# A change to a kernel

A Trainium2 kernel in Tile for eight cores. Each change is traced through the code before it is run; then its result is given, and at the end why.

## The inputs

From the reference program:

~~~python
kernel_name = 'mk_flamingo_gated_d1_seqx_r4_f5d297'
~~~

The reference program's inputs, by name, type and shape, before any split over the cores:

~~~text
x: bfloat16 [4, 512, 512]
ctx_512: bfloat16 [4, 512, 128]
g_xattn: bfloat16 [1]
g_ffn: bfloat16 [1]
L0_xattn_W: bfloat16 [1, 256]
L0_xattn_b: bfloat16 [1]
L0_ffn_w1: bfloat16 [1408, 512]
L0_ffn_w2: bfloat16 [1408, 512]
L0_ffn_w3: bfloat16 [512, 1408]
~~~

## The kernel

This version passes the check below.

~~~python
from concourse import bass, mybir
from concourse.replica_groups import get_cc_xor_peer_info
ACT = mybir.ActivationFunctionType
OP = mybir.AluOpType
AX = mybir.AxisListType
BF = mybir.dt.bfloat16
F32 = mybir.dt.float32
F16 = mybir.dt.float16
I16 = mybir.dt.int16
P = 128
D = 512
H = 1408
NJ = 11
NW = 1408 * 512
MAGIC = 1536.0
def input_shard_spec():
    return {
        "x": (("core_a", "core_b"), "hbm", None),
        "ctx_512": (("core_a", "core_b"), None, None),
    }
def kernel(tc, ins, outs):
    nc = tc.nc
    V, S, G, T, SP = nc.vector, nc.scalar, nc.gpsimd, nc.tensor, nc.sync
    out = outs[0]
    out_rows = out.rearrange("b s d -> (b s) d")
    groups = [list(range(8))]
    units = [(0, 2), (2, 4), (4, 6), (6, 8), (8, 10), (10, 11)]
    cgroups = [(0, 4), (4, 8), (8, 11)]
    from contextlib import ExitStack
    with ExitStack() as es:
        sb = es.enter_context(tc.sbuf_pool(name="sb", bufs=1))
        ps = es.enter_context(tc.psum_pool(name="ps", bufs=1))
        def st(shape, dt, name):
            return sb.tile(shape, dt, name=name)
        xb = st([P, 2, D], BF, "xb")
        xv = ins["x"][0].rearrange("(t p) d -> p t d", p=P)
        SP.dma_start(out=xb[:, 0, :], in_=xv[:, 0, :])
        ctxn = st([P, 4, P], BF, "ctxn")
        S.dma_start(out=ctxn[:], in_=ins["ctx_512"][0].rearrange("(q p) c -> p q c", p=P))
        pid = G.partition_id()
        ctxo = st([P, 2, P], BF, "ctxo")
        G.dma_start(
            out=ctxo[:],
            in_=ins["ctx_512"][0, bass.ds((pid % 2) * 256, 256), :].rearrange("(q p) c -> p q c", p=P),
        )
        wsh = st([P, 3, 704], BF, "wsh")
        for i, nm in enumerate(("L0_ffn_w1", "L0_ffn_w2", "L0_ffn_w3")):
            flat = ins[nm].rearrange("a b -> (a b)")
            G.dma_start(
                out=wsh[:, i, :],
                in_=flat[bass.ds(pid * (NW // 8), NW // 8)].rearrange("(p f) -> p f", p=P),
            )
        wcol = st([P, 2], BF, "wcol")
        S.dma_start(out=wcol[:, 0:1], in_=ins["L0_xattn_W"][0, 0:P].rearrange("(p o) -> p o", o=1))
        S.dma_start(out=wcol[:, 1:2], in_=ins["L0_xattn_W"][0, P : 2 * P].rearrange("(p o) -> p o", o=1))
        gsb = st([P, 3], BF, "gsb")
        for i, nm in enumerate(("g_xattn", "g_ffn", "L0_xattn_b")):
            S.dma_start(out=gsb[:, i : i + 1], in_=ins[nm].rearrange("(a o) -> a o", a=1).partition_broadcast(P))
        SP.dma_start(out=xb[:, 1, :], in_=xv[:, 1, :])
        w1n = st([P, NJ, D], BF, "w1n")
        w2n = st([P, NJ, D], BF, "w2n")
        w3n = st([P, 4, H], BF, "w3n")
        w1v = ins["L0_ffn_w1"].rearrange("(j p) d -> p j d", p=P)
        w2v = ins["L0_ffn_w2"].rearrange("(j p) d -> p j d", p=P)
        w3v = ins["L0_ffn_w3"].rearrange("(c p) h -> p c h", p=P)
        for a, b in cgroups:
            SP.dma_start(out=w1n[:, a:b, :], in_=w1v[:, a:b, :])
            SP.dma_start(out=w2n[:, a:b, :], in_=w2v[:, a:b, :])
        for c in range(0, 4, 2):
            SP.dma_start(out=w3n[:, c : c + 2, :], in_=w3v[:, c : c + 2, :])
        ones = st([P, P], F32, "ones")
        V.memset(ones[:], 1.0)
        nhalf = st([P, 1], F32, "nhalf")
        V.memset(nhalf[:], -0.5)
        idb = st([P, P], BF, "idb")
        onesb = st([P, P], BF, "onesb")
        V.memset(onesb[:], 1.0)
        G.affine_select(idb[:], onesb[:], pattern=[[1, P]], compare_op=OP.is_equal, fill=0.0, base=0, channel_multiplier=-1)
        idh = st([P, P], F16, "idh")
        V.tensor_copy(idh[:], idb[:])
        wsum = st([P, 3], F32, "wsum")
        for i in range(3):
            V.tensor_reduce(wsum[:, i : i + 1], wsh[:, i, :], axis=AX.X, op=OP.add, apply_absolute_value=True)
        pt = ps.tile([P, 512], F32, name="sm", tag="sm")
        T.matmul(pt[0:1, 0:3], ones[:, 0:1], wsum[:], start=True, stop=True)
        part = st([1, 4], F32, "part")
        V.memset(part[:], 0.0)
        V.tensor_copy(part[:, 0:3], pt[0:1, 0:3])
        every = st([1, 8, 4], F32, "every")
        recv = st([P, 14, D], BF, "recv")
        with tc.collective(replica_groups=groups, shared_outs=[every[:]], sems=1) as cc:
            inc = cc.remote_dma_broadcast_einops(every[:], part[:], remote_sem=cc.sems[0], repeat="R p f -> S p R f")
            cc.wait_inc(cc.sems[0], inc, acquire=[every[:]])
        pb = ps.tile([P, 512], F32, name="sm", tag="sm")
        T.matmul(pb[:, 0:32], ones[0:1, :], every[:].rearrange("p r f -> p (r f)"), start=True, stop=True)
        wm = st([P, 4], F32, "wm")
        V.tensor_reduce(wm[:], pb[:, 0:32].rearrange("p (r f) -> p f r", r=8), axis=AX.X, op=OP.add)
        V.tensor_scalar(wm[:], wm[:], 1.0 / NW, 1e-5, op0=OP.mult, op1=OP.max)
        ws = st([P, 4], F32, "ws")
        V.reciprocal(ws[:], wm[:])
        tg = st([P, 2], F32, "tg")
        S.activation(tg[:], gsb[:, 0:2], ACT.Tanh)
        k3 = st([P, 1], F32, "k3")
        V.tensor_scalar(k3[:], tg[:, 0:1], 0.3, None, op0=OP.mult)
        k4 = st([P, 1], F32, "k4")
        V.tensor_scalar(k4[:], tg[:, 0:1], 0.4, None, op0=OP.mult)
        ct = ps.tile([P, 1024], BF, name="tp", tag="tp", bufs=2)
        for q in range(4):
            T.transpose(ct[:, q * P : (q + 1) * P], ctxn[:, q, :], idb[:])
        for q in range(2):
            T.transpose(ct[:, (4 + q) * P : (5 + q) * P], ctxo[:, q, :], idb[:])
        ctT = st([P, 6 * P], BF, "ctT")
        V.tensor_copy(ctT[:], ct[:, 0 : 6 * P])
        wjb = st([P, P], BF, "wjb")
        V.tensor_scalar(wjb[:], onesb[:], wcol[:, 1:2], None, op0=OP.mult)
        sib = st([P, 2], F32, "sib")
        psi = ps.tile([P, 512], F32, name="sm", tag="sm")
        for t in range(2):
            T.matmul(psi[:, t : t + 1], ctT[:, (4 + t) * P : (5 + t) * P], wcol[:, 0:1], start=True, stop=True)
        V.tensor_scalar(sib[:], psi[:, 0:2], gsb[:, 2:3], 0.5, op0=OP.add, op1=OP.mult)
        psj = ps.tile([P, 512], F32, name="o", tag="o")
        T.matmul(psj[:], wjb[:], ctT[:, 0:512], start=True, stop=True)
        th = st([P, 2, D], F32, "th")
        thm = st([P, 2], F32, "thm")
        for t in range(2):
            S.activation(th[:, t, :], psj[:], ACT.Tanh, bias=sib[:, t : t + 1], scale=0.5, accum_out=thm[:, t : t + 1])
        V.tensor_scalar(thm[:], thm[:], 1.0 / D, None, op0=OP.mult)
        c = st([P, 2, D], F32, "c")
        xq = st([P, 2, D], F16, "xq")
        xT = st([P, 2, 4, P], BF, "xT")
        stt = st([P, 2, 6], F32, "stt")
        mv = st([P, 2, 2], F32, "mv")
        rr = st([P, 2], F32, "rr")
        xc = st([P, 2, D], F32, "xc")
        sc_ = st([P, 2, D], F32, "sc_")
        mx = st([P, 2], F32, "mx")
        isx = st([P, 2], F32, "isx")
        ss = st([P, 2], F32, "ss")
        junk = st([P, D], F32, "junk")
        s12 = st([P, 2, 2], F32, "s12")
        fl2 = st([P, 2], F32, "fl2")
        kk = st([P, 2], F32, "kk")
        for t in range(2):
            c1 = slice(t, t + 1)
            V.bn_stats(stt[:, t, :], xb[:, t, :])
            V.bn_aggr(mv[:, t, :], stt[:, t, :])
            V.tensor_scalar(rr[:, c1], mv[:, t, 1:2], 1e-5, None, op0=OP.add)
            G.tensor_tensor(rr[:, c1], rr[:, c1], nhalf[:], op=OP.pow)
            V.tensor_scalar(sc_[:, t, :], th[:, t, :], thm[:, c1], k3[:], op0=OP.subtract, op1=OP.mult)
            V.tensor_scalar(xc[:, t, :], xb[:, t, :], mv[:, t, 0:1], None, op0=OP.subtract)
            V.tensor_scalar(rr[:, c1], rr[:, c1], k4[:], 1.0, op0=OP.mult, op1=OP.add)
            V.scalar_tensor_tensor(c[:, t, :], xc[:, t, :], rr[:, c1], sc_[:, t, :], op0=OP.mult, op1=OP.add)
            V.tensor_reduce(mx[:, c1], c[:, t, :], axis=AX.X, op=OP.max, apply_absolute_value=True)
            V.tensor_scalar(mx[:, c1], mx[:, c1], 3.1622777e-11, 1.0 / 127.0, op0=OP.max, op1=OP.mult)
            V.reciprocal(isx[:, c1], mx[:, c1])
            V.tensor_scalar(xq[:, t, :], c[:, t, :], isx[:, c1], MAGIC, op0=OP.mult, op1=OP.add)
            tp = ps.tile([P, 1024], F16, name="tp", tag="tp", bufs=2)
            for k in range(4):
                T.transpose(tp[:, k * P : (k + 1) * P], xq[:, t, k * P : (k + 1) * P], idh[:])
            V.tensor_scalar(xT[:, t].rearrange("p k m -> p (k m)"), tp[:, 0:512], MAGIC, None, op0=OP.subtract)
            S.activation(junk[:], c[:, t, :], ACT.Square, accum_out=ss[:, c1])
            V.tensor_scalar(ss[:, c1], ss[:, c1], (1.0 + 1e-6) / D, 1e-11, op0=OP.mult, op1=OP.add)
            G.tensor_tensor(ss[:, c1], ss[:, c1], nhalf[:], op=OP.pow)
            V.tensor_scalar(ss[:, c1], ss[:, c1], mx[:, c1], None, op0=OP.mult)
            V.tensor_scalar(s12[:, t, :], wm[:, 0:2], ss[:, c1], None, op0=OP.mult)
            V.reciprocal(fl2[:, c1], s12[:, t, 1:2])
            V.tensor_scalar(fl2[:, c1], fl2[:, c1], 1e-8, None, op0=OP.mult)
            V.tensor_scalar(kk[:, c1], thm[:, c1], 1.0, k3[:], op0=OP.add, op1=OP.mult)
            V.tensor_scalar(kk[:, c1], kk[:, c1], mv[:, t, 0:1], None, op0=OP.add)
        w1T = st([P, NJ, 4, P], BF, "w1T")
        w2T = st([P, NJ, 4, P], BF, "w2T")
        w3T = st([P, NJ, D], BF, "w3T")
        wi = es.enter_context(tc.sbuf_pool(name="wi", bufs=3))
        cnt = [0]
        def quant_unit(tp, n, dst, scale_ap):
            q = wi.tile([P, 1024], I16, name="q", tag="q")
            if cnt[0] % 2 == 0:
                S.activation(q[:, 0:n], tp[:, 0:n], ACT.Copy, scale=scale_ap)
            else:
                V.tensor_scalar(q[:, 0:n], tp[:, 0:n], scale_ap, None, op0=OP.mult)
            cnt[0] += 1
            V.tensor_scalar(dst, q[:, 0:n], 1.0, -1.0, op0=OP.min, op1=OP.max)
        def w12_unit(wn, wT, i, u):
            a, b = u
            tp = ps.tile([P, 1024], BF, name="tp", tag="tp", bufs=2)
            for j in range(a, b):
                for k in range(4):
                    o = ((j - a) * 4 + k) * P
                    T.transpose(tp[:, o : o + P], wn[:, j, k * P : (k + 1) * P], idb[:])
            n = (b - a) * 512
            quant_unit(tp, n, wT[:, a:b].rearrange("p j k m -> p (j k m)"), ws[:, i : i + 1])
        def w3_unit(u):
            a, b = u
            tp = ps.tile([P, 1024], BF, name="tp", tag="tp", bufs=2)
            for j in range(a, b):
                for k in range(4):
                    o = ((j - a) * 4 + k) * P
                    T.transpose(tp[:, o : o + P], w3n[:, k, j * P : (j + 1) * P], idb[:])
            n = (b - a) * 512
            quant_unit(tp, n, w3T[:, a:b].rearrange("p j m -> p (j m)"), ws[:, 2:3])
        av = st([P, 2, H], F32, "av")
        amx = st([P, 2, 3], F32, "amx")
        asq = st([P, 2, 3], F32, "asq")
        junk2 = st([P, 512], F32, "junk2")
        gt = es.enter_context(tc.sbuf_pool(name="gt", bufs=2))
        def stage1(t, gi):
            a, b = cgroups[gi]
            n = (b - a) * P
            pg = ps.tile([P, 512], F32, name="pg", tag="pg", bufs=2)
            pu = ps.tile([P, 512], F32, name="pu", tag="pu", bufs=2)
            for k in range(4):
                T.matmul(pg[:, 0:n], xT[:, t, k, :], w1T[:, a:b, k, :], start=(k == 0), stop=(k == 3))
            for k in range(4):
                T.matmul(pu[:, 0:n], xT[:, t, k, :], w2T[:, a:b, k, :], start=(k == 0), stop=(k == 3))
            gate = gt.tile([P, 512], F32, name="gate", tag="gate")
            S.activation(gate[:, 0:n], pg[:, 0:n], ACT.Silu, scale=s12[:, t, 0:1])
            asl = av[:, t, a * P : b * P]
            V.tensor_tensor(asl, pu[:, 0:n], gate[:, 0:n], op=OP.mult)
            V.tensor_reduce(amx[:, t, gi : gi + 1], asl, axis=AX.X, op=OP.max, apply_absolute_value=True)
            S.activation(junk2[:, 0:n], asl, ACT.Square, accum_out=asq[:, t, gi : gi + 1])
        for gi in range(3):
            for u in units[gi * 2 : gi * 2 + 2]:
                w12_unit(w1n, w1T, 0, u)
                w12_unit(w2n, w2T, 1, u)
            stage1(0, gi)
        for gi in range(3):
            stage1(1, gi)
        for u in units:
            w3_unit(u)
        am = st([P, 2], F32, "am")
        ia = st([P, 2], F32, "ia")
        sa = st([P, 2], F32, "sa")
        yy = st([P, 2], F32, "yy")
        aq = st([P, 2, H], F16, "aq")
        aT = st([P, 2, NJ, P], BF, "aT")
        ob = st([P, 2, D], BF, "ob")
        s22 = st([P, 2], F32, "s22")
        def mid(t):
            c1 = slice(t, t + 1)
            V.tensor_reduce(am[:, c1], amx[:, t, :], axis=AX.X, op=OP.max)
            V.tensor_scalar(am[:, c1], am[:, c1], fl2[:, c1], 1.0 / 127.0, op0=OP.max, op1=OP.mult)
            V.reciprocal(ia[:, c1], am[:, c1])
            for a, b in cgroups:
                sl = slice(a * P, b * P)
                V.tensor_scalar(aq[:, t, sl], av[:, t, sl], ia[:, c1], MAGIC, op0=OP.mult, op1=OP.add)
                tp = ps.tile([P, 1024], F16, name="tp", tag="tp", bufs=2)
                for j in range(a, b):
                    T.transpose(tp[:, (j - a) * P : (j - a + 1) * P], aq[:, t, j * P : (j + 1) * P], idh[:])
                n = (b - a) * P
                V.tensor_scalar(aT[:, t, a:b].rearrange("p j m -> p (j m)"), tp[:, 0:n], MAGIC, None, op0=OP.subtract)
            V.tensor_reduce(sa[:, c1], asq[:, t, :], axis=AX.X, op=OP.add)
            V.tensor_tensor(s22[:, c1], s12[:, t, 1:2], s12[:, t, 1:2], op=OP.mult)
            V.tensor_scalar(sa[:, c1], sa[:, c1], s22[:, c1], 1.0 / H, op0=OP.mult, op1=OP.mult)
            V.tensor_scalar(sa[:, c1], sa[:, c1], 1e-6, None, op0=OP.add)
            G.tensor_tensor(sa[:, c1], sa[:, c1], nhalf[:], op=OP.pow)
            V.tensor_scalar(yy[:, c1], am[:, c1], s12[:, t, 1:2], wm[:, 2:3], op0=OP.mult, op1=OP.mult)
            V.tensor_scalar(yy[:, c1], yy[:, c1], sa[:, c1], tg[:, 1:2], op0=OP.mult, op1=OP.mult)
            G.tensor_scalar(c[:, t, :], c[:, t, :], kk[:, c1], None, op0=OP.add)
        def stage3(t):
            c1 = slice(t, t + 1)
            po = ps.tile([P, 512], F32, name="o", tag="o")
            for j in range(NJ):
                T.matmul(po[:], aT[:, t, j, :], w3T[:, j, :], start=(j == 0), stop=(j == NJ - 1))
            V.scalar_tensor_tensor(ob[:, t, :], po[:], yy[:, c1], c[:, t, :], op0=OP.mult, op1=OP.add)
        mid(0)
        stage3(0)
        mid(1)
        stage3(1)
        with tc.collective(replica_groups=groups, shared_outs=[recv[:]], sems=2) as cc:
            for arm in tc.SwitchCoreId([mybir.EngineType.Pool, mybir.EngineType.SP], n=256):
                me = arm.logical % 8
                if me != 0:
                    peer = get_cc_xor_peer_info(arm.logical, me, node_id_4=arm.node_id_4)
                    for t in range(2):
                        cc.remote_dma(
                            recv[:, t * 7 + me - 1, :], ob[:, t, :], remote_sem=cc.sems[t],
                            pid=peer.peer_pid, routing_id=peer.peer_routing_id, dma_engine_mask=peer.peer_dma_mask,
                        )
                else:
                    cc.wait_entry_barrier(synchronizes=[])
                    total = 0
                    for r in range(1, 8):
                        back = get_cc_xor_peer_info(arm.logical + r, r, node_id_4=arm.node_id_4)
                        total += bin(back.peer_dma_mask).count("1")
                    for t in range(2):
                        SP.dma_start(out=out_rows[t * P : (t + 1) * P, :], in_=ob[:, t, :])
                        cc.wait_inc(cc.sems[t], total, acquire=[recv[:, t * 7 : t * 7 + 7, :]])
                        dst = out_rows.rearrange("(r h p) d -> p r h d", r=8, h=2)
                        SP.dma_start(out=dst[:, 1:8, t, :], in_=recv[:, t * 7 : t * 7 + 7, :])
~~~

## The check

Each version is built for the chip and then run in the instruction-level simulator with its race detector on. The run must end, and the outputs must be finite and agree with the reference within bounds. A version can fail by a data race, a semaphore race, a deadlock, NaN or inf, wrong values, a read of memory that it has not written, or a refusal by the build. The simulator fills memory that was never written with NaN and refuses most reads of bytes that still belong to an earlier tile. Tile gives a tile its slot at its first write; tiles of one tag take their slots in the order in which the code first writes them, while other ready work may be reordered; a deadlock over slots is found when the kernel is built. The race detector takes semaphore waits and drains, with what follows from them, as order. Queue order serves between TensorE's matmuls and transposes, except in the row-tile case below; on another engine it does not order a compute instruction's write after an earlier compute instruction's read, whatever the distance. It also counts as data races, when nothing orders them, two engines on one PSUM bank and 32-partition quadrant, reads included; two matmuls from different row tiles of one tiling mode into one bank and quadrant; and two Pool instructions in which different Q7 cores both read or both write the same 16 partitions, the cores being counted from each operand's start partition. A wait on an engine's compute instruction covers its earlier compute instructions. Most reads of SBUF or PSUM bytes last written under another tensor's name are refused, padding included.

## Change 1, to the kernel above

~~~diff
--- before.py
+++ after.py
@@ -17,6 +17,7 @@
     return {
         "x": (("core_a", "core_b"), "hbm", None),
         "ctx_512": (("core_a", "core_b"), None, None),
+        "L0_ffn_w3": (("core_a", "core_b", "hbm"), None),
     }
 def kernel(tc, ins, outs):
     nc = tc.nc
@@ -32,99 +33,102 @@
         ps = es.enter_context(tc.psum_pool(name="ps", bufs=1))
         def st(shape, dt, name):
             return sb.tile(shape, dt, name=name)
+        def dep(frm, to):
+            tc.add_manual_dep(
+                frm.ins, to.ins.name,
+                mybir.DependencyInfo(mybir.DependencyClass.Sync, mybir.DependencyReason.DATA), reason="order",
+            )
         xb = st([P, 2, D], BF, "xb")
         xv = ins["x"][0].rearrange("(t p) d -> p t d", p=P)
-        SP.dma_start(out=xb[:, 0, :], in_=xv[:, 0, :])
         ctxn = st([P, 4, P], BF, "ctxn")
+        w3n = st([64, H], BF, "w3n")
+        wsh = st([P, 2, 704], BF, "wsh")
+        S.dma_start(out=xb[:, 0, :], in_=xv[:, 0, :])
+        SP.dma_start(out=w3n[:], in_=ins["L0_ffn_w3"][:, :])
         S.dma_start(out=ctxn[:], in_=ins["ctx_512"][0].rearrange("(q p) c -> p q c", p=P))
-        pid = G.partition_id()
-        ctxo = st([P, 2, P], BF, "ctxo")
-        G.dma_start(
-            out=ctxo[:],
-            in_=ins["ctx_512"][0, bass.ds((pid % 2) * 256, 256), :].rearrange("(q p) c -> p q c", p=P),
-        )
-        wsh = st([P, 3, 704], BF, "wsh")
-        for i, nm in enumerate(("L0_ffn_w1", "L0_ffn_w2", "L0_ffn_w3")):
+        pidS = SP.partition_id()
+        for i, nm in enumerate(("L0_ffn_w1", "L0_ffn_w2")):
             flat = ins[nm].rearrange("a b -> (a b)")
-            G.dma_start(
+            SP.dma_start(
                 out=wsh[:, i, :],
-                in_=flat[bass.ds(pid * (NW // 8), NW // 8)].rearrange("(p f) -> p f", p=P),
+                in_=flat[bass.ds(pidS * (NW // 8), NW // 8)].rearrange("(p f) -> p f", p=P),
             )
+        S.dma_start(out=xb[:, 1, :], in_=xv[:, 1, :])
         wcol = st([P, 2], BF, "wcol")
-        S.dma_start(out=wcol[:, 0:1], in_=ins["L0_xattn_W"][0, 0:P].rearrange("(p o) -> p o", o=1))
-        S.dma_start(out=wcol[:, 1:2], in_=ins["L0_xattn_W"][0, P : 2 * P].rearrange("(p o) -> p o", o=1))
+        G.dma_start(out=wcol[:], in_=ins["L0_xattn_W"][0].rearrange("(c p) -> p c", p=P))
         gsb = st([P, 3], BF, "gsb")
-        for i, nm in enumerate(("g_xattn", "g_ffn", "L0_xattn_b")):
-            S.dma_start(out=gsb[:, i : i + 1], in_=ins[nm].rearrange("(a o) -> a o", a=1).partition_broadcast(P))
-        SP.dma_start(out=xb[:, 1, :], in_=xv[:, 1, :])
+        for i, nm in enumerate(("L0_xattn_b", "g_xattn", "g_ffn")):
+            G.dma_start(out=gsb[:, i : i + 1], in_=ins[nm].rearrange("(a o) -> a o", a=1).partition_broadcast(P))
         w1n = st([P, NJ, D], BF, "w1n")
         w2n = st([P, NJ, D], BF, "w2n")
-        w3n = st([P, 4, H], BF, "w3n")
         w1v = ins["L0_ffn_w1"].rearrange("(j p) d -> p j d", p=P)
         w2v = ins["L0_ffn_w2"].rearrange("(j p) d -> p j d", p=P)
-        w3v = ins["L0_ffn_w3"].rearrange("(c p) h -> p c h", p=P)
-        for a, b in cgroups:
-            SP.dma_start(out=w1n[:, a:b, :], in_=w1v[:, a:b, :])
-            SP.dma_start(out=w2n[:, a:b, :], in_=w2v[:, a:b, :])
-        for c in range(0, 4, 2):
-            SP.dma_start(out=w3n[:, c : c + 2, :], in_=w3v[:, c : c + 2, :])
+        chunks = []
+        for a, b in units:
+            for wn, wv in ((w1n, w1v), (w2n, w2v)):
+                d = SP.dma_start(out=wn[:, a:b, :], in_=wv[:, a:b, :])
+                if len(chunks) >= 3:
+                    dep(d, chunks[-3])
+                chunks.append(d)
+        onesb = st([P, 512], BF, "onesb")
+        V.memset(onesb[:], 1.0)
+        idb = st([P, P], BF, "idb")
+        G.affine_select(idb[:], onesb[:, 0:P], pattern=[[1, P]], compare_op=OP.is_equal, fill=0.0, base=0, channel_multiplier=-1)
+        warm = st([P, 2], F32, "warm")
+        S.activation(warm[:, 0:1], onesb[:, 0:1], ACT.Silu)
         ones = st([P, P], F32, "ones")
         V.memset(ones[:], 1.0)
         nhalf = st([P, 1], F32, "nhalf")
         V.memset(nhalf[:], -0.5)
-        idb = st([P, P], BF, "idb")
-        onesb = st([P, P], BF, "onesb")
-        V.memset(onesb[:], 1.0)
-        G.affine_select(idb[:], onesb[:], pattern=[[1, P]], compare_op=OP.is_equal, fill=0.0, base=0, channel_multiplier=-1)
         idh = st([P, P], F16, "idh")
-        V.tensor_copy(idh[:], idb[:])
         wsum = st([P, 3], F32, "wsum")
-        for i in range(3):
-            V.tensor_reduce(wsum[:, i : i + 1], wsh[:, i, :], axis=AX.X, op=OP.add, apply_absolute_value=True)
-        pt = ps.tile([P, 512], F32, name="sm", tag="sm")
-        T.matmul(pt[0:1, 0:3], ones[:, 0:1], wsum[:], start=True, stop=True)
+        V.memset(wsum[:], 0.0)
         part = st([1, 4], F32, "part")
         V.memset(part[:], 0.0)
-        V.tensor_copy(part[:, 0:3], pt[0:1, 0:3])
+        pw = ps.tile([P, 512], F32, name="o", tag="o")
+        for i in range(7):
+            T.matmul(pw[:], onesb[:, 0:P], onesb[:], start=True, stop=True)
+        V.tensor_copy(idh[:], idb[:])
         every = st([1, 8, 4], F32, "every")
+        w3all = st([P, 8, NJ, 64], BF, "w3all")
         recv = st([P, 14, D], BF, "recv")
-        with tc.collective(replica_groups=groups, shared_outs=[every[:]], sems=1) as cc:
-            inc = cc.remote_dma_broadcast_einops(every[:], part[:], remote_sem=cc.sems[0], repeat="R p f -> S p R f")
-            cc.wait_inc(cc.sems[0], inc, acquire=[every[:]])
-        pb = ps.tile([P, 512], F32, name="sm", tag="sm")
-        T.matmul(pb[:, 0:32], ones[0:1, :], every[:].rearrange("p r f -> p (r f)"), start=True, stop=True)
-        wm = st([P, 4], F32, "wm")
-        V.tensor_reduce(wm[:], pb[:, 0:32].rearrange("p (r f) -> p f r", r=8), axis=AX.X, op=OP.add)
-        V.tensor_scalar(wm[:], wm[:], 1.0 / NW, 1e-5, op0=OP.mult, op1=OP.max)
-        ws = st([P, 4], F32, "ws")
-        V.reciprocal(ws[:], wm[:])
+        cc = es.enter_context(
+            tc.collective(replica_groups=groups, shared_outs=[every[:], w3all[:], recv[:]], sems=4)
+        )
+        pidT = T.partition_id()
+        ct = ps.tile([P, 1024], BF, name="tp", tag="tp", bufs=3)
+        for q in range(4):
+            T.transpose(ct[:, q * P : (q + 1) * P], ctxn[:, q, :], idb[:])
+        ctT = st([P, 4 * P], BF, "ctT")
+        V.tensor_copy(ctT[:], ct[:, 0 : 4 * P])
+        wjb = st([P, P], BF, "wjb")
+        V.tensor_scalar(wjb[:], onesb[:, 0:P], wcol[:, 1:2], None, op0=OP.mult)
+        sib = st([P, 2], F32, "sib")
+        psi = ps.tile([P, 512], F32, name="sm", tag="sm")
+        for t in range(2):
+            T.matmul(
+                psi[:, t : t + 1], ctT[:, bass.ds((pidT % 2) * 256 + t * P, P)], wcol[:, 0:1], start=True, stop=True
+            )
+        V.tensor_scalar(sib[:], psi[:, 0:2], gsb[:, 0:1], 0.5, op0=OP.add, op1=OP.mult)
+        psj = ps.tile([P, 512], F32, name="o", tag="o")
+        T.matmul(psj[:], wjb[:], ctT[:], start=True, stop=True)
         tg = st([P, 2], F32, "tg")
-        S.activation(tg[:], gsb[:, 0:2], ACT.Tanh)
+        S.activation(tg[:], gsb[:, 1:3], ACT.Tanh)
         k3 = st([P, 1], F32, "k3")
         V.tensor_scalar(k3[:], tg[:, 0:1], 0.3, None, op0=OP.mult)
         k4 = st([P, 1], F32, "k4")
         V.tensor_scalar(k4[:], tg[:, 0:1], 0.4, None, op0=OP.mult)
-        ct = ps.tile([P, 1024], BF, name="tp", tag="tp", bufs=2)
-        for q in range(4):
-            T.transpose(ct[:, q * P : (q + 1) * P], ctxn[:, q, :], idb[:])
-        for q in range(2):
-            T.transpose(ct[:, (4 + q) * P : (5 + q) * P], ctxo[:, q, :], idb[:])
-        ctT = st([P, 6 * P], BF, "ctT")
-        V.tensor_copy(ctT[:], ct[:, 0 : 6 * P])
-        wjb = st([P, P], BF, "wjb")
-        V.tensor_scalar(wjb[:], onesb[:], wcol[:, 1:2], None, op0=OP.mult)
-        sib = st([P, 2], F32, "sib")
-        psi = ps.tile([P, 512], F32, name="sm", tag="sm")
-        for t in range(2):
-            T.matmul(psi[:, t : t + 1], ctT[:, (4 + t) * P : (5 + t) * P], wcol[:, 0:1], start=True, stop=True)
-        V.tensor_scalar(sib[:], psi[:, 0:2], gsb[:, 2:3], 0.5, op0=OP.add, op1=OP.mult)
-        psj = ps.tile([P, 512], F32, name="o", tag="o")
-        T.matmul(psj[:], wjb[:], ctT[:, 0:512], start=True, stop=True)
         th = st([P, 2, D], F32, "th")
         thm = st([P, 2], F32, "thm")
-        for t in range(2):
-            S.activation(th[:, t, :], psj[:], ACT.Tanh, bias=sib[:, t : t + 1], scale=0.5, accum_out=thm[:, t : t + 1])
-        V.tensor_scalar(thm[:], thm[:], 1.0 / D, None, op0=OP.mult)
+        wjunk = st([64, H], BF, "wjunk")
+        S.activation(wjunk[:], w3n[:], ACT.Abs, accum_out=wsum[0:64, 2:3])
+        for i in range(2):
+            V.tensor_reduce(wsum[:, i : i + 1], wsh[:, i, :], axis=AX.X, op=OP.add, apply_absolute_value=True)
+        pt = ps.tile([P, 512], F32, name="sm", tag="sm")
+        T.matmul(pt[0:1, 0:3], ones[:, 0:1], wsum[:], start=True, stop=True)
+        V.tensor_copy(part[:, 0:3], pt[0:1, 0:3])
+        inc = cc.remote_dma_broadcast_einops(every[:], part[:], remote_sem=cc.sems[0], repeat="R p f -> S p R f")
+        cc.wait_inc(cc.sems[0], inc, acquire=[every[:]])
         c = st([P, 2, D], F32, "c")
         xq = st([P, 2, D], F16, "xq")
         xT = st([P, 2, 4, P], BF, "xT")
@@ -136,68 +140,84 @@
         mx = st([P, 2], F32, "mx")
         isx = st([P, 2], F32, "isx")
         ss = st([P, 2], F32, "ss")
+        nk = st([P, 2], F32, "nk")
         junk = st([P, D], F32, "junk")
         s12 = st([P, 2, 2], F32, "s12")
         fl2 = st([P, 2], F32, "fl2")
         kk = st([P, 2], F32, "kk")
-        for t in range(2):
+        wm = st([P, 4], F32, "wm")
+        ws = st([P, 4], F32, "ws")
+        def stats(t):
             c1 = slice(t, t + 1)
             V.bn_stats(stt[:, t, :], xb[:, t, :])
             V.bn_aggr(mv[:, t, :], stt[:, t, :])
             V.tensor_scalar(rr[:, c1], mv[:, t, 1:2], 1e-5, None, op0=OP.add)
             G.tensor_tensor(rr[:, c1], rr[:, c1], nhalf[:], op=OP.pow)
-            V.tensor_scalar(sc_[:, t, :], th[:, t, :], thm[:, c1], k3[:], op0=OP.subtract, op1=OP.mult)
-            V.tensor_scalar(xc[:, t, :], xb[:, t, :], mv[:, t, 0:1], None, op0=OP.subtract)
             V.tensor_scalar(rr[:, c1], rr[:, c1], k4[:], 1.0, op0=OP.mult, op1=OP.add)
-            V.scalar_tensor_tensor(c[:, t, :], xc[:, t, :], rr[:, c1], sc_[:, t, :], op0=OP.mult, op1=OP.add)
+            V.tensor_scalar(nk[:, c1], mv[:, t, 0:1], -1.0, rr[:, c1], op0=OP.mult, op1=OP.mult)
+            G.tensor_scalar(xc[:, t, :], xb[:, t, :], rr[:, c1], nk[:, c1], op0=OP.mult, op1=OP.add)
+        def xchain(t):
+            c1 = slice(t, t + 1)
+            S.activation(th[:, t, :], psj[:], ACT.Tanh, bias=sib[:, t : t + 1], scale=0.5, accum_out=thm[:, t : t + 1])
+            V.tensor_scalar(thm[:, c1], thm[:, c1], 1.0 / D, k3[:], op0=OP.mult, op1=OP.mult)
+            if t == 0:
+                V.tensor_scalar(sc_[:, t, :], th[:, t, :], k3[:], thm[:, c1], op0=OP.mult, op1=OP.subtract)
+            else:
+                V.tensor_scalar(nk[:, c1], thm[:, c1], -1.0, None, op0=OP.mult)
+                G.tensor_scalar(sc_[:, t, :], th[:, t, :], k3[:], nk[:, c1], op0=OP.mult, op1=OP.add)
+            V.tensor_tensor(c[:, t, :], xc[:, t, :], sc_[:, t, :], op=OP.add)
             V.tensor_reduce(mx[:, c1], c[:, t, :], axis=AX.X, op=OP.max, apply_absolute_value=True)
             V.tensor_scalar(mx[:, c1], mx[:, c1], 3.1622777e-11, 1.0 / 127.0, op0=OP.max, op1=OP.mult)
             V.reciprocal(isx[:, c1], mx[:, c1])
             V.tensor_scalar(xq[:, t, :], c[:, t, :], isx[:, c1], MAGIC, op0=OP.mult, op1=OP.add)
-            tp = ps.tile([P, 1024], F16, name="tp", tag="tp", bufs=2)
+            tp = ps.tile([P, 1024], F16, name="tp", tag="tp", bufs=3)
             for k in range(4):
                 T.transpose(tp[:, k * P : (k + 1) * P], xq[:, t, k * P : (k + 1) * P], idh[:])
             V.tensor_scalar(xT[:, t].rearrange("p k m -> p (k m)"), tp[:, 0:512], MAGIC, None, op0=OP.subtract)
             S.activation(junk[:], c[:, t, :], ACT.Square, accum_out=ss[:, c1])
             V.tensor_scalar(ss[:, c1], ss[:, c1], (1.0 + 1e-6) / D, 1e-11, op0=OP.mult, op1=OP.add)
             G.tensor_tensor(ss[:, c1], ss[:, c1], nhalf[:], op=OP.pow)
-            V.tensor_scalar(ss[:, c1], ss[:, c1], mx[:, c1], None, op0=OP.mult)
-            V.tensor_scalar(s12[:, t, :], wm[:, 0:2], ss[:, c1], None, op0=OP.mult)
+            V.tensor_scalar(s12[:, t, :], wm[:, 0:2], ss[:, c1], mx[:, c1], op0=OP.mult, op1=OP.mult)
             V.reciprocal(fl2[:, c1], s12[:, t, 1:2])
             V.tensor_scalar(fl2[:, c1], fl2[:, c1], 1e-8, None, op0=OP.mult)
-            V.tensor_scalar(kk[:, c1], thm[:, c1], 1.0, k3[:], op0=OP.add, op1=OP.mult)
-            V.tensor_scalar(kk[:, c1], kk[:, c1], mv[:, t, 0:1], None, op0=OP.add)
+            V.tensor_scalar(kk[:, c1], thm[:, c1], k3[:], mv[:, t, 0:1], op0=OP.add, op1=OP.add)
+            G.tensor_scalar(c1k[:, t, :], c[:, t, :], kk[:, c1], 1.0, op0=OP.add, op1=OP.mult)
+        c1k = st([P, 2, D], F32, "c1k")
+        def wmeans():
+            pb = ps.tile([P, 512], F32, name="sm", tag="sm")
+            T.matmul(pb[:, 0:32], ones[0:1, :], every[:].rearrange("p r f -> p (r f)"), start=True, stop=True)
+            V.tensor_reduce(wm[:], pb[:, 0:32].rearrange("p (r f) -> p f r", r=8), axis=AX.X, op=OP.add)
+            V.tensor_scalar(wm[:], wm[:], 1.0 / NW, 1e-5, op0=OP.mult, op1=OP.max)
+            V.reciprocal(ws[:], wm[:])
         w1T = st([P, NJ, 4, P], BF, "w1T")
         w2T = st([P, NJ, 4, P], BF, "w2T")
-        w3T = st([P, NJ, D], BF, "w3T")
-        wi = es.enter_context(tc.sbuf_pool(name="wi", bufs=3))
-        cnt = [0]
-        def quant_unit(tp, n, dst, scale_ap):
+        wi = es.enter_context(tc.sbuf_pool(name="wi", bufs=4))
+        def quant(tp, n, dst, sc, mode):
             q = wi.tile([P, 1024], I16, name="q", tag="q")
-            if cnt[0] % 2 == 0:
-                S.activation(q[:, 0:n], tp[:, 0:n], ACT.Copy, scale=scale_ap)
+            if mode == "raw":
+                S.activation(dst, tp[:, 0:n], ACT.Copy)
+                V.tensor_scalar(q[:, 0:n], dst, sc, None, op0=OP.mult)
+            elif mode == "act":
+                S.activation(q[:, 0:n], tp[:, 0:n], ACT.Copy, scale=sc)
             else:
-                V.tensor_scalar(q[:, 0:n], tp[:, 0:n], scale_ap, None, op0=OP.mult)
-            cnt[0] += 1
+                V.tensor_scalar(q[:, 0:n], tp[:, 0:n], sc, None, op0=OP.mult)
             V.tensor_scalar(dst, q[:, 0:n], 1.0, -1.0, op0=OP.min, op1=OP.max)
-        def w12_unit(wn, wT, i, u):
+        def w12_unit(wn, wT, i, u, mode):
             a, b = u
-            tp = ps.tile([P, 1024], BF, name="tp", tag="tp", bufs=2)
+            tp = ps.tile([P, 1024], BF, name="tp", tag="tp", bufs=3)
             for j in range(a, b):
                 for k in range(4):
                     o = ((j - a) * 4 + k) * P
                     T.transpose(tp[:, o : o + P], wn[:, j, k * P : (k + 1) * P], idb[:])
             n = (b - a) * 512
-            quant_unit(tp, n, wT[:, a:b].rearrange("p j k m -> p (j k m)"), ws[:, i : i + 1])
-        def w3_unit(u):
-            a, b = u
-            tp = ps.tile([P, 1024], BF, name="tp", tag="tp", bufs=2)
-            for j in range(a, b):
-                for k in range(4):
-                    o = ((j - a) * 4 + k) * P
-                    T.transpose(tp[:, o : o + P], w3n[:, k, j * P : (j + 1) * P], idb[:])
-            n = (b - a) * 512
-            quant_unit(tp, n, w3T[:, a:b].rearrange("p j m -> p (j m)"), ws[:, 2:3])
+            quant(tp, n, wT[:, a:b].rearrange("p j k m -> p (j k m)"), ws[:, i : i + 1], mode)
+        w3q = st([P, NJ, 64], BF, "w3q")
+        def w3_shard():
+            tp = ps.tile([P, 1024], BF, name="tp", tag="tp", bufs=3)
+            for j in range(NJ):
+                T.transpose(tp[:, j * 64 : (j + 1) * 64], w3n[:, j * P : (j + 1) * P], idb[0:64, 0:64])
+            quant(tp, NJ * 64, w3q[:].rearrange("p j m -> p (j m)"), ws[:, 2:3], "raw")
+            return cc.remote_dma_broadcast_einops(w3all[:].rearrange("p r j d -> p r (j d)"), w3q[:].rearrange("p j m -> p (j m)"), remote_sem=cc.sems[1], repeat="R p f -> S p R f")
         av = st([P, 2, H], F32, "av")
         amx = st([P, 2, 3], F32, "amx")
         asq = st([P, 2, 3], F32, "asq")
@@ -206,8 +226,8 @@
         def stage1(t, gi):
             a, b = cgroups[gi]
             n = (b - a) * P
-            pg = ps.tile([P, 512], F32, name="pg", tag="pg", bufs=2)
-            pu = ps.tile([P, 512], F32, name="pu", tag="pu", bufs=2)
+            pg = ps.tile([P, 512], F32, name="pg", tag="pg", bufs=3)
+            pu = ps.tile([P, 512], F32, name="pg", tag="pg", bufs=3)
             for k in range(4):
                 T.matmul(pg[:, 0:n], xT[:, t, k, :], w1T[:, a:b, k, :], start=(k == 0), stop=(k == 3))
             for k in range(4):
@@ -218,15 +238,6 @@
             V.tensor_tensor(asl, pu[:, 0:n], gate[:, 0:n], op=OP.mult)
             V.tensor_reduce(amx[:, t, gi : gi + 1], asl, axis=AX.X, op=OP.max, apply_absolute_value=True)
             S.activation(junk2[:, 0:n], asl, ACT.Square, accum_out=asq[:, t, gi : gi + 1])
-        for gi in range(3):
-            for u in units[gi * 2 : gi * 2 + 2]:
-                w12_unit(w1n, w1T, 0, u)
-                w12_unit(w2n, w2T, 1, u)
-            stage1(0, gi)
-        for gi in range(3):
-            stage1(1, gi)
-        for u in units:
-            w3_unit(u)
         am = st([P, 2], F32, "am")
         ia = st([P, 2], F32, "ia")
         sa = st([P, 2], F32, "sa")
@@ -240,10 +251,11 @@
             V.tensor_reduce(am[:, c1], amx[:, t, :], axis=AX.X, op=OP.max)
             V.tensor_scalar(am[:, c1], am[:, c1], fl2[:, c1], 1.0 / 127.0, op0=OP.max, op1=OP.mult)
             V.reciprocal(ia[:, c1], am[:, c1])
-            for a, b in cgroups:
+            for gi, (a, b) in enumerate(cgroups):
                 sl = slice(a * P, b * P)
-                V.tensor_scalar(aq[:, t, sl], av[:, t, sl], ia[:, c1], MAGIC, op0=OP.mult, op1=OP.add)
-                tp = ps.tile([P, 1024], F16, name="tp", tag="tp", bufs=2)
+                E = G if t == 0 else V
+                E.tensor_scalar(aq[:, t, sl], av[:, t, sl], ia[:, c1], MAGIC, op0=OP.mult, op1=OP.add)
+                tp = ps.tile([P, 1024], F16, name="tp", tag="tp", bufs=3)
                 for j in range(a, b):
                     T.transpose(tp[:, (j - a) * P : (j - a + 1) * P], aq[:, t, j * P : (j + 1) * P], idh[:])
                 n = (b - a) * P
@@ -255,35 +267,63 @@
             G.tensor_tensor(sa[:, c1], sa[:, c1], nhalf[:], op=OP.pow)
             V.tensor_scalar(yy[:, c1], am[:, c1], s12[:, t, 1:2], wm[:, 2:3], op0=OP.mult, op1=OP.mult)
             V.tensor_scalar(yy[:, c1], yy[:, c1], sa[:, c1], tg[:, 1:2], op0=OP.mult, op1=OP.mult)
-            G.tensor_scalar(c[:, t, :], c[:, t, :], kk[:, c1], None, op0=OP.add)
         def stage3(t):
             c1 = slice(t, t + 1)
             po = ps.tile([P, 512], F32, name="o", tag="o")
             for j in range(NJ):
-                T.matmul(po[:], aT[:, t, j, :], w3T[:, j, :], start=(j == 0), stop=(j == NJ - 1))
-            V.scalar_tensor_tensor(ob[:, t, :], po[:], yy[:, c1], c[:, t, :], op0=OP.mult, op1=OP.add)
-        mid(0)
-        stage3(0)
-        mid(1)
-        stage3(1)
-        with tc.collective(replica_groups=groups, shared_outs=[recv[:]], sems=2) as cc:
+                T.matmul(
+                    po[:].rearrange("p (r d) -> p r d", r=8), aT[:, t, j, :], w3all[:, :, j, :],
+                    start=(j == 0), stop=(j == NJ - 1),
+                )
+            V.scalar_tensor_tensor(ob[:, t, :], po[:], yy[:, c1], c1k[:, t, :], op0=OP.mult, op1=OP.add)
+        def gather(t):
             for arm in tc.SwitchCoreId([mybir.EngineType.Pool, mybir.EngineType.SP], n=256):
                 me = arm.logical % 8
+                sl = recv[:, t * 7 : t * 7 + 7, :]
                 if me != 0:
                     peer = get_cc_xor_peer_info(arm.logical, me, node_id_4=arm.node_id_4)
-                    for t in range(2):
-                        cc.remote_dma(
-                            recv[:, t * 7 + me - 1, :], ob[:, t, :], remote_sem=cc.sems[t],
-                            pid=peer.peer_pid, routing_id=peer.peer_routing_id, dma_engine_mask=peer.peer_dma_mask,
-                        )
+                    cc.remote_dma(
+                        recv[:, t * 7 + me - 1, :], ob[:, t, :], remote_sem=cc.sems[2 + t],
+                        pid=peer.peer_pid, routing_id=peer.peer_routing_id, dma_engine_mask=peer.peer_dma_mask,
+                    )
                 else:
                     cc.wait_entry_barrier(synchronizes=[])
                     total = 0
                     for r in range(1, 8):
                         back = get_cc_xor_peer_info(arm.logical + r, r, node_id_4=arm.node_id_4)
                         total += bin(back.peer_dma_mask).count("1")
-                    for t in range(2):
-                        SP.dma_start(out=out_rows[t * P : (t + 1) * P, :], in_=ob[:, t, :])
-                        cc.wait_inc(cc.sems[t], total, acquire=[recv[:, t * 7 : t * 7 + 7, :]])
-                        dst = out_rows.rearrange("(r h p) d -> p r h d", r=8, h=2)
-                        SP.dma_start(out=dst[:, 1:8, t, :], in_=recv[:, t * 7 : t * 7 + 7, :])
+                    SP.dma_start(out=out_rows[t * P : (t + 1) * P, :], in_=ob[:, t, :])
+                    cc.wait_inc(cc.sems[2 + t], total, acquire=[sl])
+                    dst = out_rows.rearrange("(r h p) d -> p r h d", r=8, h=2)
+                    SP.dma_start(out=dst[:, 1:8, t, :], in_=sl)
+        stats(0)
+        stats(1)
+        w12_unit(w1n, w1T, 0, units[0], "raw")
+        w12_unit(w2n, w2T, 1, units[0], "raw")
+        xchain(0)
+        w12_unit(w1n, w1T, 0, units[1], "raw")
+        wmeans()
+        w12_unit(w2n, w2T, 1, units[1], "act")
+        stage1(0, 0)
+        inc3 = w3_shard()
+        cc.wait_inc(cc.sems[1], inc3, acquire=[w3all[:]])
+        xchain(1)
+        w12_unit(w1n, w1T, 0, units[2], "act")
+        w12_unit(w2n, w2T, 1, units[2], "dve")
+        w12_unit(w1n, w1T, 0, units[3], "act")
+        w12_unit(w2n, w2T, 1, units[3], "act")
+        stage1(0, 1)
+        w12_unit(w1n, w1T, 0, units[4], "act")
+        w12_unit(w2n, w2T, 1, units[4], "dve")
+        w12_unit(w1n, w1T, 0, units[5], "act")
+        w12_unit(w2n, w2T, 1, units[5], "act")
+        stage1(0, 2)
+        mid(0)
+        stage1(1, 0)
+        stage1(1, 1)
+        stage1(1, 2)
+        stage3(0)
+        gather(0)
+        mid(1)
+        stage3(1)
+        gather(1)
~~~

### Trace

1. The hunks, in order.
 - The input spec shards `L0_ffn_w3` on its first dimension over three axes, so 512/8 = 64 rows a core.
 - The loads move between queues, `w3n` becomes [64, 1408], `wsh` loses its third plane, `ctxo` goes, and `dep` adds manual edges between weight chunks.
 - `onesb` widens to 512, and `warm`, seven `pw` matmuls and a memset of `wsum` are added.
 - One collective with 4 semaphores now covers `every`, `w3all` and `recv`.
 - `psi` takes a register-offset slice of `ctT`.
 - The loop over t splits into `stats` and `xchain`. The lines that make `wm` and `ws` move into a function `wmeans`.
 - `quant` gets the modes raw, act and dve. `w3_shard` broadcasts the quantized w3.
 - Tag tp goes to 3 bufs, and pg and pu share tag pg with 3.
 - `mid` runs on G for t = 0, `stage3` reads `w3all`, and `gather(t)` replaces the last collective.
 - A call list at the end sets the traced order.

2. PSUM slots. Tag sm has 1 bank, tag o 1, tag tp 3 (1024 two-byte elements = 2 KiB) and tag pg 3: 8 of 8 banks. It fits exactly, since the old pu tag is gone. In tag o, `pw` is written first, then `psj`, then `po` for t = 0. `psj` is last read in `xchain(1)`, traced before `stage3(0)`, so no cycle arises there. Tag sm goes `psi`, `pt`, `pb`, each read out before the next is written.

3. w3 shapes. `w3n[:, j*P:(j+1)*P]` is [64, 128], its transpose [128, 64], and the identity is `idb[0:64, 0:64]`. For j = 0 the columns are 0..63, for j = 5 320..383, for j = 10 640..703. That is 704 of 1024. `w3all` [P, 8, 11, 64] rearranges to "p r (j d)" with 704 per r, matching `w3q`. In `stage3` the slice `w3all[:, :, j, :]` is 8 × 64 = 512 columns against one 2 KiB bank. Shapes agree.

4. wsum. Are rows 64..127 of column 2 written? `V.memset(wsum[:], 0.0)` covers them, and the ScalarE `accum_out=wsum[0:64, 2:3]` comes later in code order. Columns 0 and 1 are filled by the two reductions. The `pt` matmul reads written bytes. `part` is memset, then columns 0..2 are copied. This closes.

5. Arithmetic in `xchain`. `xc` now holds (x − mean)·rr through `nk` = −mean·rr, and `sc_` = th·k3 − thm·k3 with `thm` already multiplied by k3. For t = 1, `nk` is rewritten as −thm after the G read of it, which Tile's access history orders. `kk` = thm + k3 + mean, equal to the old (1 + thm)·k3 + mean. `c1k` is created after the `def` but before the calls, so the name resolves. Values agree with the old formulas, given a valid `wm`.

6. Loads and `psi`. `gsb` columns are now b, g_xattn, g_ffn, and the readers use 0:1 and 1:3: consistent. The offset `(pidT % 2) * 256 + t * P` reaches 384 + 128 = 512 at most, inside `ctT`. In `dep`, d is tied to the chunk three earlier. Which end waits is not settled by the printed lines; no fault is counted there.

7. The moved writes of `wm` and `ws`. Before, they were written right after the exchange, ahead of every reader. Now the only writers are inside `wmeans`: `V.tensor_reduce(wm[:], ...)`, `V.tensor_scalar(wm[:], wm[:], ...)` and `V.reciprocal(ws[:], wm[:])`. The tiles themselves are only declared earlier by `st`, and no memset touches them. The question is whether any reader is traced before `wmeans()`.

8. Running the call list by hand.
 - Calls 1 and 2 are `stats(0)` and `stats(1)`. They read `xb`, `mv`, `rr`, `k4` and `nk`, not `wm`.
 - Call 3 is `w12_unit(w1n, w1T, 0, units[0], "raw")`. (a, b) = (0, 2), eight transposes, n = 1024. `quant` copies `tp` to `dst` on ScalarE, then issues `V.tensor_scalar(q[:, 0:n], dst, sc, None, op0=OP.mult)` with sc = `ws[:, 0:1]`.
 - Call 4 does the same with `ws[:, 1:2]`.
 - Call 5, `xchain(0)`, issues `V.tensor_scalar(s12[:, t, :], wm[:, 0:2], ss[:, c1], mx[:, c1], ...)`.
 - Call 6 is another raw unit with `ws[:, 0:1]`.
 - Call 7 is `wmeans()`.
 So three raw units and one `s12` read precede the first write.

9. Could scheduling put the write first? Tile records RAW, WAR and WAW from the order in which instructions are traced. A read traced before the write yields at most a write-after-read edge, which holds `wmeans` behind those reads. The raw mode defers only the scale to a second instruction of the same call; nothing is queued past `wmeans`. The `cc.wait_inc` on `every` guards `every`, not `ws`. No line closes it: `ws` and `wm` have no written bytes, nor a slot given by a write, when they are first read.

10. What follows from the reads. The scale for `w1T[:, 0:2]` would be NaN or leftovers, and `s12` for t = 0, its reciprocal `fl2` and later `yy` would be contaminated. The first event, however, is the read itself in call 3, before any value spreads.

11. Remaining places. `gather(0)` and `gather(1)` use sems[2] and sems[3] separately, with the same totals as before, and each rank writes its own `recv` row t·7 + me − 1, at most 13 of 14. The broadcasts have sems[0] and sems[1]. G operands in `mid` and `xchain` are all SBUF. No second certain fault appears.

12. Weighing. The read of `ws` and then `wm` ahead of `wmeans()` is certain on every schedule, on every core. NaN downstream is a consequence, and a refusal while building is a lesser possibility if the builder itself rejects a read of an unwritten tile. The forecast is a read of memory never written.

Verdict before the run: it reads memory that it has not written, or goes out of bounds (chance of passing: 3 in 100).

### Result

The version read memory that it had not written, or went out of bounds.

~~~text
concourse.bass_interp.WorkerFailure: Worker process crashed during simulation: 1 (exit code 1), 2 (exit code 1), 3 (exit code 1), 4 (exit code 1), 5 (exit code 1), 6 (exit code 1), 7 (exit code 1), 8 (exit code 1)
Worker 1 raised RuntimeError: Attempt to read data for sbuf tensor ws_214 (id: 51) accessed memory that's uninitialized
(The other workers' errors are in this exception's `raised`, and on stderr.)
~~~

## Trying a fix

Steps 7 and 8 found it: the message's `ws_214` is `ws`, read by call 3's raw unit before `wmeans()` is traced at call 7, on all eight workers. A repair must trace `wmeans()` before call 3; that also covers `wm` in `xchain(0)`.

~~~diff
--- before.py
+++ after.py
@@ -299,9 +299,9 @@
         stats(0)
         stats(1)
+        wmeans()
         w12_unit(w1n, w1T, 0, units[0], "raw")
         w12_unit(w2n, w2T, 1, units[0], "raw")
         xchain(0)
         w12_unit(w1n, w1T, 0, units[1], "raw")
-        wmeans()
         w12_unit(w2n, w2T, 1, units[1], "act")
         stage1(0, 0)
~~~

Every reader of `ws` and `wm` now follows its writer in the traced order, so each gets a read-after-write edge. The `pb` tile still follows `psi` and `pt` in tag sm, so the bank order is unchanged, and `every` depends on nothing that moved. What remains is what the first stop hid: the register slice in `psi`, the w3 broadcast and two entry barrier waits in one collective. Their formulas and counts agree, so a pass is likelier than not. Chance of passing: 72 in 100.

The patched version passed the check.

The run confirms that with `wmeans()` traced after `stats(1)` no read of `ws` or `wm` comes too early; the patched version was not run on a chip. This cures the fault. It gives up part of the intended order: the `pb` matmul, which needs `every`, is now traced ahead of the early transposes, and may hold them. Only Worker 1's error is printed, so "on all eight workers" rests on the code, which traces the same order on every core. The "must" before the patch is too strict: the raw units' scale instructions, with what follows them, and the `s12` lines could instead be traced after `wmeans()` where it stood.

## Why change 1 failed

Tile draws dependencies from the traced order, so a read traced ahead of every write of a tile waits for no write of it, and the write stays behind it. The fault comes from the order of the final call list. Before the change, `wm` and `ws` were written right after the exchange, ahead of every reader.

A chip would be harmed too (not run): the code scales early weight tiles and `s12` by whatever those SBUF bytes held.

The trace in hindsight. The forecast was right. Step 8 decided it by walking the call list, and step 9 closed the remaining way out, that scheduling might put the write first. The result settles step 12's doubt whether the builder would refuse the read: the kernel was built and failed in simulation. That fits step 10, which put the first bad read in call 3, though the message names no instruction.

Step 1 has one false line, "`mid` runs on G for t = 0": only the `aq` scaling goes through `E = G if t == 0 else V`; most other lines of `mid` stay on V. Nothing rested on it.

Step 6 left the waiting end of `dep` open, and neither run settles it. Step 11 named no second fault, and the patched version showed none in the check.

To carry over. When a producer is moved into a function that is called later in a Tile kernel, walk the final call list and check that every reader that needs the values it writes, including through scale operands passed to helpers, is traced after that call.
